# Gated per-token cross-attention with a top-one routed expert feed-forward

A Trainium2 kernel in raw Bass, and a series of changes to it. Each change is traced through the code, then its result is given.

Each engine runs its own instruction stream, and explicit semaphores alone order the streams against one another. In `slots`, two 128-token tiles per step go through projections, 16 by 16 attention for every token, the gated residual, the expert choice and a scatter of rows into `routed_rows`, with neighbouring steps overlapped. The PSUM tensors `tr`, `pr`, `so` and `qg` are written by the tensor engine and read by the vector and scalar engines, so each of their 2 KiB banks is handed over by counted waits. After the attention steps the vector engine builds a table of row blocks and their experts. `block_slots` then runs the two-layer feed-forward over those blocks through rings of eight buffers and scatters the results to `out`.

## The inputs

The reference program's inputs, by name, type and shape:

~~~text
x: float32 [8, 512, 256]
ctx_1024: float32 [8, 512, 256]
g_xattn: float32 [1]
g_ffn: float32 [1]
L0_xattn_Wq: float32 [256, 256]
L0_xattn_Wk: float32 [256, 256]
L0_xattn_Wv: float32 [256, 256]
L0_xattn_Wo: float32 [256, 256]
L0_ffn_Wg: float32 [256, 8]
L0_ffn_bg: float32 [8]
L0_ffn_W1: float32 [8, 256, 256]
L0_ffn_b1: float32 [8, 256]
L0_ffn_W2: float32 [8, 256, 256]
L0_ffn_b2: float32 [8, 256]
~~~

## The kernel

This version passes the check below.

~~~python
from contextlib import ExitStack
import concourse.bass as bass
from concourse import mybir
ALU = mybir.AluOpType
ACT = mybir.ActivationFunctionType
AX = mybir.AxisListType
F32 = mybir.dt.float32
BF16 = mybir.dt.bfloat16
I32 = mybir.dt.int32
U32 = mybir.dt.uint32
P = 128
D = 256
KC = D // P
H = 16
EPS = 1e-5
GB = 4
T8 = 8
T_DVE = 2
E = 8
DE = D + E
RING = 8
ROW = D + 4
C_ID, C_TRI, C_MASK, C_REV, C_BASE, C_TRI8 = 0, P, 2 * P, 2 * P + 8, 2 * P + 16, 2 * P + 24
C_TOK = C_TRI8 + 64
C_NUM = C_TOK + 32
C_BLK = C_NUM + E * 32
C_END = C_BLK + 4
def wait(eng, sem, value):
    if isinstance(value, int) and value <= 0:
        return
    eng.wait_ge(sem, value)
def wait_apart(eng, sem, value, passed):
    if isinstance(value, int) and value <= 0:
        return
    eng.wait_ge(sem, value)
    eng.sem_inc(passed, 1)
class Steps:
    def __init__(self, eng, sem, call, per_call):
        self.eng, self.sem, self.base, self.per, self.at = eng, sem, call * per_call, per_call, 0
    def then(self, ins, passed=None):
        ins.then_inc(self.sem, 1)
        self.at += 1
        assert self.at <= self.per
        if passed is None:
            self.eng.wait_ge(self.sem, self.base + self.at)
        else:
            wait_apart(self.eng, self.sem, self.base + self.at, passed)
def flamingo_block(nc, x, x_t, ctx_t, g_x, g_f, w_kv, w_qg, w_o, wo_t, bg, w1b, w2, b2, consts, out):
    tokens = x.shape[0]
    tiles = tokens // P
    pairs = tiles // 2
    region = P + tokens
    blocks = tiles + E - 1
    x_v = x.rearrange("(p j) d -> p j d", p=P)
    rows = nc.dram_tensor("routed_rows", (E * region, ROW), F32).ap()
    with ExitStack() as stack:
        def sb(name, shape, dt=F32):
            return stack.enter_context(nc.sbuf_tensor("sb_" + name, shape, dt))
        def ps(name, shape):
            return stack.enter_context(nc.psum_tensor("ps_" + name, shape, F32))
        def sem(name):
            return stack.enter_context(nc.semaphore(name))
        cst = sb("cst", [P, C_END])
        wkv = sb("wkv", [P, 2, KC, D])
        wqg = sb("wqg", [P, KC, DE])
        wqg_c = sb("wqg_c", [P, KC, DE])
        wo_sb = sb("wo", [P, KC, D])
        wog = sb("wog", [P, KC, DE])
        mean_w = sb("mean_w", [P, P])
        bg_sb = sb("bg", [P, E])
        w2_sb = sb("w2", [P, E, KC, D])
        b2_sb = sb("b2", [P, E, D])
        gates = sb("gates", [P, 2])
        tg = sb("tg", [P, 2])
        tri = sb("tri", [P, P], BF16)
        ones = sb("ones", [P, P], BF16)
        neg_half = sb("neg_half", [P, 2])
        x_sb = sb("x", [P, tiles, D])
        ct = sb("ct", [P, KC, 2, P])
        st = sb("st", [P, 2, 6])
        mv = sb("mv", [P, 2, 2])
        ve = sb("ve", [P, 2])
        rstd = sb("rstd", [P, 2])
        xt = sb("xt", [P, KC, 2, P])
        q_n = sb("q_n", [P, 2, D])
        xg = sb("xg", [P, pairs, 2, E])
        y_q = sb("y_q", [P, 32, H])
        y_k = sb("y_k", [P, 32, H])
        y_v = sb("y_v", [P, 32, H])
        qt = sb("qt", [P, 32, H])
        kt = sb("kt", [P, 32, H])
        vt = sb("vt", [P, 32, H])
        kb = sb("kb", [P, 32, T8, H])
        vb = sb("vb", [P, 32, T8, H])
        mx = sb("mx", [P, 2, 32])
        pe_x = sb("pe_x", [P, 2, 512])
        sm = sb("sm", [P, 2, 32])
        rs = sb("rs", [P, 2, 32])
        rt = sb("rt", [P, 2, 32])
        at = sb("at", [P, 2, GB, 4, H])
        om = sb("om", [P, 2, H, 32])
        cn = sb("cn", [P, 2, H, H])
        ot = sb("ot", [P, KC, 2, P])
        xs = sb("xs", [P, 2, ROW])
        st1 = sb("st1", [P, 2, 6])
        ve1 = sb("ve1", [P, 2])
        lg = sb("lg", [P, 2, E])
        lm = sb("lm", [P, 2])
        le = sb("le", [P, 2, E])
        lw = sb("lw", [P, 2])
        oh = sb("oh", [P, 2, E])
        oh_b = sb("oh_b", [P, 2, E], BF16)
        base = sb("base", [P, E])
        rb = sb("rb", [P, 2, E])
        tot = sb("tot", [P, 2, E])
        pos = sb("pos", [P, 2])
        pos_i = sb("pos_i", [P, 2], U32)
        pad_row = sb("pad_row", [P, ROW])
        nbm = sb("nbm", [P, E, 32])
        nb = sb("nb", [P, E])
        cmm = sb("cmm", [P, E, E])
        cum = sb("cum", [P, 2, E])
        org = sb("org", [P, E])
        fin = sb("fin", [P, E])
        past = sb("past", [P, 2, E])
        mine = sb("mine", [P, 2, E])
        at_row = sb("at_row", [P, 2, E])
        slack = sb("slack", [P, E])
        lap = sb("lap", [P, 2])
        lap_d = sb("lap_d", [P, 2, 32], BF16)
        skip = sb("skip", [P, 64])
        tab_f = sb("tab_f", [P, 2, 2, 32])
        tab_t = sb("tab_t", [P, 2, 64])
        tab = sb("tab", [P, 2, 64], I32)
        w1_sb = [sb(f"w1_{i}", [P, KC * D + KC]) for i in range(RING)]
        xb = [sb(f"xb_{i}", [P, ROW]) for i in range(RING)]
        xbn = [sb(f"xbn_{i}", [P, D]) for i in range(2)]
        xbt = [sb(f"xbt_{i}", [P, KC, P]) for i in range(2)]
        ht = [sb(f"ht_{i}", [P, KC, P]) for i in range(2)]
        yo = [sb(f"yo_{i}", [P, D]) for i in range(2)]
        yf = [sb(f"yf_{i}", [P, D]) for i in range(2)]
        tok_i = [sb(f"tok_i_{i}", [P, 1], U32) for i in range(2)]
        tr = [ps(f"tr{i}", [P, 512]) for i in range(2)]
        pr = ps("pr", [P, 1024])
        so = ps("so", [P, 1024])
        qg = ps("qg", [P, 1024])
        rank_ps = qg[:, DE:DE + 4 * E]
        cst_in, gate_in, late_in = sem("cst_in"), sem("gate_in"), sem("late_in")
        wk_in, wv_in, wq_in, wo_in = sem("wk_in"), sem("wv_in"), sem("wq_in"), sem("wo_in")
        x_in, xt_in, ct_in = sem("x_in"), sem("xt_in"), sem("ct_in")
        setup_step, consts_ok, zero_ok = sem("setup_step"), sem("consts_ok"), sem("zero_ok")
        tanh_ok, mean_done, wqg_ok = sem("tanh_ok"), sem("mean_done"), sem("wqg_ok")
        wog_done, wog_ok = sem("wog_done"), sem("wog_ok")
        passed_dve, passed_pool = sem("passed_dve"), sem("passed_pool")
        ln_step, ln_var, ln_pow, qn_done = sem("ln_step"), sem("ln_var"), sem("ln_pow"), sem("qn_done")
        q_done, k_done, v_done = sem("q_done"), sem("k_done"), sem("v_done")
        yq_out, yk_out, yv_out = sem("yq_out"), sem("yk_out"), sem("yv_out")
        qt_done, kt_done, vt_done = sem("qt_done"), sem("kt_done"), sem("vt_done")
        qt_out, kt_out, vt_out = sem("qt_out"), sem("kt_out"), sem("vt_out")
        kb_done, vb_done = sem("kb_done"), sem("vb_done")
        score_done = sem("score_done")
        max_done, sub_done, exp_done = sem("max_done"), sem("sub_done"), sem("exp_done")
        at_done, at_out = sem("at_done"), sem("at_out")
        sum_done, inv_done, rt_done = sem("sum_done"), sem("inv_done"), sem("rt_done")
        av_done = sem("av_done")
        om_done = sem("om_done")
        cn_done, ot_done, ot_out, wo_done = sem("cn_done"), sem("ot_done"), sem("ot_out"), sem("wo_done")
        res_step, res_var, res_pow = sem("res_step"), sem("res_var"), sem("res_pow")
        pick_step, oh_done, rank_done = sem("pick_step"), sem("oh_done"), sem("rank_done")
        pos_step, rank_read, pos_done = sem("pos_step"), sem("rank_read"), sem("pos_done")
        routed = sem("routed")
        pad_in = sem("pad_in")
        tab_step, tab_done = sem("tab_step"), sem("tab_done")
        lap_done, lap_spread = sem("lap_done"), sem("lap_spread")
        xb_in = [sem(f"xb_in{i}") for i in range(RING)]
        w1_in = [sem(f"w1_in{i}") for i in range(RING)]
        xbn_done, xbt_done, xbt_out = sem("xbn_done"), sem("xbt_done"), sem("xbt_out")
        h_done, gelu_done = sem("h_done"), sem("gelu_done")
        y_done, yb_done, yf_done = sem("y_done"), sem("yb_done"), sem("yf_done")
        stored = [sem(f"stored{i}") for i in range(2)]
        ident = cst[:, C_ID:C_ID + P]
        block = stack.enter_context(nc.Block())
        def slots(eng, pre, slot):
            pre()
            slot(0)
            slot(1)
            with eng.Fori(2, pairs - 1) as k:
                slot(k)
            slot(pairs - 1)
            slot(pairs)
            slot(pairs + 1)
        def has(k, shift):
            return not isinstance(k, int) or 0 <= k + shift < pairs
        def block_slots(eng, slot, skew):
            for b in range(RING):
                slot(b, b, 0)
            with eng.Fori(1, blocks // RING) as turn:
                for q in range(RING):
                    slot(RING * turn + q, q, turn)
            for b in range(blocks - blocks % RING, blocks + skew):
                slot(b, b % RING, b // RING)
        def fetch_w1(eng, b, q):
            ex = eng.value_load(tab[0:1, 1, bass.ds(b, 1)], min_val=0, max_val=E - 1)
            wait(eng, gelu_done, b - RING + 1)
            eng.dma_start(w1_sb[q][:], w1b[bass.ds(ex, 1)].rearrange("a p f -> p (a f)")).then_inc(w1_in[q], 16)
        @block.sync
        def _(sp):
            def load_x(n):
                sp.wait_ge(x_in, 16 * n)
                sp.dma_start(x_sb[:, bass.ds(2 * n, 2), :], x_v[:, bass.ds(2 * n, 2), :]).then_inc(x_in, 16)
            def load(n):
                if has(n, 1):
                    load_x(n + 1)
                sp.wait_ge(v_done, n)
                sp.dma_start(ct[:].rearrange("p a b c -> p (a b c)"),
                             ctx_t[bass.ds(n, 1)].rearrange("a p f -> p (a f)")).then_inc(ct_in, 16)
                sp.wait_ge(q_done, n)
                sp.dma_start(xt[:].rearrange("p a b c -> p (a b c)"),
                             x_t[bass.ds(n, 1)].rearrange("a p f -> p (a f)")).then_inc(xt_in, 16)
            sp.dma_start(ct[:].rearrange("p a b c -> p (a b c)"), ctx_t[0]).then_inc(ct_in, 16)
            sp.dma_start(wkv[:, 0], w_kv[:, 0]).then_inc(wk_in, 16)
            sp.dma_start(wkv[:, 1], w_kv[:, 1]).then_inc(wv_in, 16)
            sp.dma_start(wqg[:], w_qg).then_inc(wq_in, 16)
            sp.dma_start(cst[:], consts).then_inc(cst_in, 16)
            sp.dma_start(x_sb[:, 0:2, :], x_v[:, 0:2, :]).then_inc(x_in, 16)
            sp.dma_start(xt[:].rearrange("p a b c -> p (a b c)"), x_t[0]).then_inc(xt_in, 16)
            sp.dma_start(gates[:, 0:1], g_x.partition_broadcast(P)).then_inc(gate_in, 16)
            sp.dma_start(gates[:, 1:2], g_f.partition_broadcast(P)).then_inc(gate_in, 16)
            sp.dma_start(bg_sb[:], bg.partition_broadcast(P)).then_inc(gate_in, 16)
            sp.dma_start(wo_sb[:], w_o).then_inc(wo_in, 16)
            sp.dma_start(wog[:, :, 0:D], wo_t).then_inc(wo_in, 16)
            load_x(1)
            load(1)
            load(2)
            sp.wait_ge(consts_ok, 1)
            sp.dma_start(rows.rearrange("(e r) w -> r e w", e=E)[0:P],
                         pad_row[:].unsqueeze(1).broadcast_to([P, E, ROW])).then_inc(pad_in, 16)
            sp.dma_start(w2_sb[:], w2).then_inc(late_in, 16)
            sp.dma_start(b2_sb[:].rearrange("p e d -> p (e d)"), b2.partition_broadcast(P)).then_inc(late_in, 16)
            with sp.Fori(3, pairs - 1) as n:
                load(n)
            load(pairs - 1)
            sp.wait_ge(tab_done, 1)
            sp.wait_ge(routed, 32 * pairs)
            sp.wait_ge(pad_in, 16)
            def fetch(b, q, turn):
                row = sp.value_load(tab[0:1, 0, bass.ds(b, 1)], min_val=0, max_val=(E - 1) * region + tokens)
                wait(sp, yf_done, b - RING + 1)
                sp.dma_start(xb[q][:], rows[bass.ds(row, P), :]).then_inc(xb_in[q], 16)
                if not isinstance(b, int) or b >= RING:
                    fetch_w1(sp, b, q)
            block_slots(sp, fetch, 0)
            for i in range(2):
                sp.wait_ge(stored[i], 16 * ((blocks + 1 - i) // 2))
        @block.tensor
        def _(pe):
            def project(src, w, dst, width, done):
                for s in range(2):
                    for kc in range(KC):
                        last = pe.matmul(dst[:, s * 512:s * 512 + width] if width > D else dst[:, s * D:(s + 1) * D],
                                         lhsT=src[:, kc, s, :], rhs=w[:, kc, :],
                                         start=(kc == 0), stop=(kc == KC - 1))
                last.then_inc(done, 1)
            def pr_read(n, out_sem):
                if isinstance(n, int) and n < 3:
                    wait(pe, out_sem, n)
                else:
                    pe.wait_ge(res_step, 3 * (n - 3) + 1)
            def project_k(n):
                pe.wait_ge(ct_in, 16 * (n + 1))
                pr_read(n, yk_out)
                project(ct, wkv[:, 0], pr[:, 512:1024], D, k_done)
            def project_v(n):
                pr_read(n, yv_out)
                project(ct, wkv[:, 1], pr[:, 0:512], D, v_done)
            def project_q(n):
                pe.wait_ge(xt_in, 16 * (n + 1))
                wait(pe, qn_done, n)
                wait(pe, yq_out, n)
                wait(pe, rank_read, n - 2)
                project(xt, wqg_c, qg, DE, q_done)
            def transpose_y(y, bank, done):
                for g in range(GB):
                    last = pe.transpose(tr[bank][:, g * P:(g + 1) * P],
                                        y[:, T8 * g:T8 * (g + 1), :].rearrange("p t h -> p (t h)"), ident)
                last.then_inc(done, 1)
            def transpose_k(n):
                pe.wait_ge(yk_out, n + 1)
                wait(pe, qt_out, n)
                transpose_y(y_k, 0, kt_done)
            def transpose_v(n):
                pe.wait_ge(yv_out, n + 1)
                wait(pe, vt_out, n)
                wait(pe, ot_out, n - 1)
                transpose_y(y_v, 1, vt_done)
            def transpose_q(n):
                pe.wait_ge(yq_out, n + 1)
                pe.wait_ge(kt_out, n + 1)
                wait(pe, at_out, 2 * n - 1)
                transpose_y(y_q, 0, qt_done)
            def scores(n):
                pe.wait_ge(qt_out, n + 1)
                pe.wait_ge(kb_done, 2 * n + 2)
                if isinstance(n, int) and n == 0:
                    pe.wait_ge(zero_ok, 1)
                wait(pe, om_done, 2 * n)
                for s in range(2):
                    for g in range(GB):
                        for c in range(4):
                            i = (g * 4 + c) * 2 + s
                            q = s * 512 + g * P
                            last = pe.matmul(so[32 * c:32 * c + H, q:q + P], lhsT=qt[:, i, :],
                                             rhs=kb[:, i, :, :].rearrange("p t j -> p (t j)"),
                                             start=True, stop=True)
                    last.then_inc(score_done, 1)
            def transpose_a(n, more):
                for s in range(2):
                    pe.wait_ge(exp_done, 2 * n + s + 1)
                    if more:
                        pe.wait_ge((kt_out, vt_out)[s], n + 2)
                    elif s == 1:
                        pe.wait_ge(ot_out, n)
                    for g in range(GB):
                        last = pe.transpose(tr[s][:, g * P:(g + 1) * P],
                                            pe_x[:, s, g * P:(g + 1) * P], ident)
                    last.then_inc(at_done, 1)
            def values(n, s):
                pe.wait_ge(vb_done, n + 1)
                pe.wait_ge(at_out, 2 * n + s + 1)
                for g in range(GB):
                    for c in range(4):
                        i = (g * 4 + c) * 2 + s
                        q = s * 512 + g * P
                        last = pe.matmul(so[32 * c:32 * c + H, q:q + P], lhsT=at[:, s, g, c, :],
                                         rhs=vb[:, i, :, :].rearrange("p t h -> p (t h)"),
                                         start=True, stop=True)
                last.then_inc(av_done, 1)
            def transpose_o(n):
                pe.wait_ge(cn_done, n + 1)
                for kc in range(KC):
                    for s in range(2):
                        q = (kc * 2 + s) * P
                        last = pe.transpose(tr[1][:, q:q + P],
                                            cn[:, s, 8 * kc:8 * kc + 8, :].rearrange("p h i -> p (h i)"), ident)
                last.then_inc(ot_done, 1)
            def project_o(n, more):
                pe.wait_ge(ot_out, n + 1)
                if more:
                    pe.wait_ge(yv_out, n + 3)
                    pe.wait_ge(yk_out, n + 3)
                project(ot, wog, pr, DE, wo_done)
            def ranks(n):
                pe.wait_ge(oh_done, n + 1)
                rhs = oh_b[:].rearrange("p s e -> p (s e)")
                pe.matmul(rank_ps[:, 0:2 * E], lhsT=tri[:], rhs=rhs, start=True, stop=True)
                pe.matmul(rank_ps[:, 2 * E:4 * E], lhsT=ones[:], rhs=rhs, start=True, stop=True).then_inc(rank_done, 1)
            def slot(k):
                more = has(k, 1)
                if isinstance(k, int) and k == 1:
                    pe.wait_ge(consts_ok, 1)
                if more:
                    project_k(k + 1)
                if has(k, 0):
                    scores(k)
                if has(k, -2):
                    ranks(k - 2)
                if has(k, -1):
                    transpose_o(k - 1)
                if isinstance(k, int) and k == 0:
                    pe.wait_ge(wog_ok, 1)
                if more:
                    project_v(k + 1)
                    transpose_k(k + 1)
                    project_q(k + 1)
                    transpose_v(k + 1)
                if has(k, -1):
                    project_o(k - 1, more)
                if has(k, 0):
                    transpose_a(k, more)
                if more:
                    transpose_q(k + 1)
                if has(k, 0):
                    values(k, 0)
                    values(k, 1)
            def pre():
                pe.wait_ge(wk_in, 16)
                project_k(0)
                pe.wait_ge(wq_in, 16)
                pe.wait_ge(zero_ok, 1)
                for kc in range(KC):
                    last = pe.matmul(qg[:, 0:DE], lhsT=mean_w[:], rhs=wqg[:, kc, :], start=(kc == 0), stop=(kc == KC - 1))
                last.then_inc(mean_done, 1)
                pe.wait_ge(wv_in, 16)
                project_v(0)
                pe.wait_ge(cst_in, 16)
                transpose_k(0)
                pe.wait_ge(wqg_ok, 1)
                project_q(0)
                transpose_v(0)
                pe.wait_ge(wo_in, 32)
                for hc in range(KC):
                    for kc in range(KC):
                        last = pe.matmul(pr[:, hc * E:(hc + 1) * E], lhsT=wo_sb[:, kc, hc * P:(hc + 1) * P],
                                         rhs=wqg_c[:, kc, D:DE], start=(kc == 0), stop=(kc == KC - 1))
                last.then_inc(wog_done, 1)
                transpose_q(0)
            slots(pe, pre, slot)
            def transpose_b(b, i):
                pe.wait_ge(xbn_done, b + 1)
                wait(pe, xbt_out, b - 1)
                for kc in range(KC):
                    last = pe.transpose(tr[i][:, kc * P:(kc + 1) * P], xbn[i][:, kc * P:(kc + 1) * P], ident)
                last.then_inc(xbt_done, 1)
            def layer1(b, q, turn):
                i = q % 2
                pe.wait_ge(xbt_out, b + 1)
                pe.wait_ge(w1_in[q], 16 * (turn + 1))
                wait(pe, gelu_done, b - 1)
                for ic in range(KC):
                    for kc in range(KC):
                        last = pe.matmul(pr[:, 512 * i + ic * P:512 * i + (ic + 1) * P],
                                         lhsT=w1_sb[q][:, kc * D + ic * P:kc * D + (ic + 1) * P],
                                         rhs=xbt[i][:, kc, :], start=(kc == 0), stop=(kc == KC - 1))
                last.then_inc(h_done, 1)
            def layer2(b, i):
                ex = pe.value_load(tab[0:1, 1, bass.ds(b, 1)], min_val=0, max_val=E - 1)
                pe.wait_ge(gelu_done, b + 1)
                wait(pe, yb_done, b - 1)
                for ic in range(KC):
                    last = pe.matmul(so[:, 512 * i:512 * i + D], lhsT=ht[i][:, ic, :],
                                     rhs=w2_sb[:, bass.ds(ex, 1), ic, :].rearrange("p a d -> p (a d)"),
                                     start=(ic == 0), stop=(ic == KC - 1))
                last.then_inc(y_done, 1)
            pe.wait_ge(late_in, 32)
            pe.wait_ge(tab_done, 1)
            pe.wait_ge(lap_done, 1)
            pe.matmul(qg[:, 0:64], lhsT=ones[:], rhs=lap_d[:].rearrange("p a b -> p (a b)"),
                      start=True, stop=True).then_inc(lap_spread, 1)
            transpose_b(0, 0)
            transpose_b(1, 1)
            def expert_slot(b, q, turn):
                i = q % 2
                known = isinstance(b, int)
                if not known or b < blocks:
                    layer1(b, q, turn)
                if not known or b > 0:
                    layer2(b - 1, 1 - i)
                if not known or b + 2 < blocks:
                    transpose_b(b + 2, i)
            block_slots(pe, expert_slot, 1)
        @block.scalar
        def _(act):
            def scale_q(n):
                act.wait_ge(q_done, n + 1)
                act.wait_ge(ln_pow, n + 1)
                wait(act, yq_out, n)
                for s in range(2):
                    last = act.activation(q_n[:, s, :], qg[:, 512 * s:512 * s + D], ACT.Copy, scale=rstd[:, s:s + 1])
                last.then_inc(qn_done, 1)
            def copy_qt(n):
                act.wait_ge(qt_done, n + 1)
                wait(act, score_done, 2 * n)
                act.copy(qt[:].rearrange("p a b -> p (a b)"), tr[0][:]).then_inc(qt_out, 1)
            def copy_kt(n):
                act.wait_ge(kt_done, n + 1)
                wait(act, kb_done, 2 * n)
                act.copy(kt[:].rearrange("p a b -> p (a b)"), tr[0][:]).then_inc(kt_out, 1)
            def copy_vt(n):
                act.wait_ge(vt_done, n + 1)
                wait(act, vb_done, n)
                act.copy(vt[:].rearrange("p a b -> p (a b)"), tr[1][:]).then_inc(vt_out, 1)
            def spread(dst, src, first, end):
                for t in range(first, end):
                    last = act.activation(dst[:, :, t, :], src[:], ACT.Copy, scale=cst[:, C_MASK + t:C_MASK + t + 1])
                return last
            def spread_k(n, first, end):
                if first == T_DVE:
                    wait(act, score_done, 2 * n)
                    act.wait_ge(kt_out, n + 1)
                last = spread(kb, kt, first, end)
                if end == T8:
                    last.then_inc(kb_done, 1)
            def spread_v(n):
                wait(act, av_done, 2 * n)
                act.wait_ge(vt_out, n + 1)
                spread(vb, vt, 0, T8).then_inc(vb_done, 1)
            def exps(n, s):
                act.wait_ge(sub_done, 2 * n + s + 1)
                act.activation(pe_x[:, s, :], pe_x[:, s, :], ACT.Exp, scale=float(H) ** -0.5).then_inc(exp_done, 1)
            def copy_at(n, s):
                act.wait_ge(at_done, 2 * n + s + 1)
                wait(act, av_done, 2 * n)
                act.copy(at[:, s].rearrange("p g c i -> p (g c) i"),
                         tr[s][:].rearrange("p (q w) -> p q w", w=32)[:, :, 0:H]).then_inc(at_out, 1)
            def copy_ot(n):
                act.wait_ge(ot_done, n + 1)
                wait(act, wo_done, n)
                act.copy(ot[:].rearrange("p a b c -> p (a b c)"), tr[1][:]).then_inc(ot_out, 1)
            def slot(k):
                more = has(k, 1)
                if has(k, 0):
                    spread_v(k)
                    exps(k, 0)
                if has(k, -1):
                    copy_ot(k - 1)
                if has(k, 0):
                    exps(k, 1)
                if more:
                    copy_kt(k + 1)
                    spread_k(k + 1, T_DVE, 4)
                    scale_q(k + 1)
                    copy_vt(k + 1)
                    spread_k(k + 1, 4, 6)
                if has(k, 0):
                    copy_at(k, 0)
                    copy_at(k, 1)
                if more:
                    spread_k(k + 1, 6, 7)
                    copy_qt(k + 1)
                    spread_k(k + 1, 7, T8)
            def pre():
                copy_kt(0)
                spread_k(0, T_DVE, 5)
                scale_q(0)
                spread_k(0, 5, T8)
                copy_vt(0)
                copy_qt(0)
                act.wait_ge(gate_in, 48)
                act.activation(tg[:], gates[:], ACT.Tanh).then_inc(tanh_ok, 1)
            slots(act, pre, slot)
            def expert_slot(b, q, turn):
                i = q % 2
                known = isinstance(b, int)
                if not known or b < blocks:
                    act.wait_ge(h_done, b + 1)
                    wait(act, y_done, b - 1)
                    for ic in range(KC):
                        last = act.activation(ht[i][:, ic, :], pr[:, 512 * i + ic * P:512 * i + (ic + 1) * P], ACT.Gelu,
                                              bias=w1_sb[q][:, KC * D + ic:KC * D + ic + 1])
                    last.then_inc(gelu_done, 1)
                if not known or b + 2 < blocks:
                    copy_xbt(b + 2, i)
                if known and b + 3 < RING:
                    fetch_w1(act, b + 3, b + 3)
            def copy_xbt(b, i):
                act.wait_ge(xbt_done, b + 1)
                wait(act, h_done, b - 1)
                act.copy(xbt[i][:].rearrange("p a b -> p (a b)"), tr[i][:, 0:KC * P]).then_inc(xbt_out, 1)
            act.wait_ge(tab_done, 1)
            for b in range(3):
                fetch_w1(act, b, b)
            copy_xbt(0, 0)
            copy_xbt(1, 1)
            block_slots(act, expert_slot, 0)
        @block.vector
        def _(dve):
            def stats_x(n):
                step = Steps(dve, ln_step, n, 2)
                dve.wait_ge(x_in, 16 * (n + 1))
                wait(dve, ln_pow, n)
                for s in range(2):
                    last = dve.bn_stats(st[:, s, :], x_sb[:, bass.ds(2 * n + s, 1), :].rearrange("p a d -> p (a d)"))
                step.then(last, passed_dve)
                for s in range(2):
                    last = dve.bn_aggr(mv[:, s, :], st[:, s, :])
                step.then(last)
                dve.tensor_scalar(ve[:], mv[:, :, 1], EPS, None, ALU.add).then_inc(ln_var, 1)
            def turn_k(n):
                dve.wait_ge(k_done, n + 1)
                wait(dve, kt_done, n)
                dve.transpose(y_k[:].rearrange("p t h -> p h t"),
                              pr[:, 512:1024].rearrange("p (s h i) -> p h s i", s=2, h=H)).then_inc(yk_out, 1)
            def turn_v(n):
                dve.wait_ge(v_done, n + 1)
                wait(dve, vt_done, n)
                dve.transpose(y_v[:].rearrange("p t j -> p j t"),
                              pr[:, 0:512].rearrange("p (s h j) -> p j s h", s=2, h=H)).then_inc(yv_out, 1)
            def turn_q(n):
                dve.wait_ge(qn_done, n + 1)
                dve.tensor_copy(xg[:, bass.ds(n, 1)].rearrange("p a s e -> p (a s) e"),
                                qg[:].rearrange("p (s c) -> p s c", s=2)[:, :, D:DE])
                wait(dve, qt_done, n)
                dve.transpose(y_q[:].rearrange("p t h -> p h t"),
                              q_n[:].rearrange("p s (h i) -> p h s i", h=H)).then_inc(yq_out, 1)
            def spread_k(n):
                dve.wait_ge(kt_out, n + 1)
                wait(dve, score_done, 2 * n)
                for t in range(T_DVE):
                    last = dve.tensor_scalar(kb[:, :, t, :], kt[:], cst[:, C_MASK + t:C_MASK + t + 1], None, ALU.mult)
                last.then_inc(kb_done, 1)
            def shift(n, s):
                dve.wait_ge(score_done, 2 * n + s + 1)
                sv = so[:, 512 * s:512 * (s + 1)].rearrange("p (t j) -> p t j", j=H)
                dve.tensor_reduce(mx[:, s, :], sv, AX.X, ALU.max).then_inc(max_done, 1)
                wait(dve, at_done, 2 * n)
                dve.wait_ge(max_done, 2 * n + s + 1)
                dve.tensor_tensor(pe_x[:, s, :].rearrange("p (t j) -> p t j", j=H), sv,
                                  mx[:, s, :].unsqueeze(2).broadcast_to([P, 32, H]), ALU.subtract).then_inc(sub_done, 1)
            def sums(n, s):
                dve.wait_ge(exp_done, 2 * n + s + 1)
                dve.tensor_reduce(sm[:, s, :], pe_x[:, s, :].rearrange("p (t j) -> p t j", j=H), AX.X, ALU.add).then_inc(sum_done, 1)
            def invert(n):
                dve.wait_ge(sum_done, 2 * n + 2)
                dve.reciprocal(rs[:], sm[:]).then_inc(inv_done, 1)
                dve.wait_ge(inv_done, n + 1)
                wait(dve, cn_done, n)
                dve.transpose(rt[:].rearrange("p s t -> p (s t)"), rs[:].rearrange("p s t -> p (s t)")).then_inc(rt_done, 1)
            def turn_o(n, s):
                wait(dve, cn_done, n)
                dve.wait_ge(av_done, 2 * n + s + 1)
                dve.transpose(om[:, s], so[:, 512 * s:512 * (s + 1)].rearrange("p (t h) -> p h t", h=H)).then_inc(om_done, 1)
            def residual(n):
                step = Steps(dve, res_step, n, 3)
                dve.wait_ge(wo_done, n + 1)
                wait(dve, routed, 32 * n)
                pr_s = pr[:].rearrange("p (s c) -> p s c", s=2)
                dve.scalar_tensor_tensor(xs[:, :, 0:D], pr_s[:, :, 0:D], tg[:, 0:1],
                                         x_sb[:, bass.ds(2 * n, 2), :], ALU.mult, ALU.add)
                step.then(dve.scalar_tensor_tensor(lg[:], pr_s[:, :, D:DE], tg[:, 0:1],
                                                   xg[:, bass.ds(n, 1)].rearrange("p a s e -> p (a s) e"), ALU.mult, ALU.add))
                for s in range(2):
                    last = dve.bn_stats(st1[:, s, :], xs[:, s, 0:D])
                step.then(last, passed_dve)
                for s in range(2):
                    last = dve.bn_aggr(xs[:, s, D:D + 2], st1[:, s, :])
                step.then(last)
                dve.tensor_scalar(ve1[:], xs[:, :, D + 1], EPS, None, ALU.add).then_inc(res_var, 1)
                dve.tensor_copy(xs[:, :, D + 2], cst[:, bass.ds(C_TOK + 2 * n, 2)])
            def wide(ap):
                return ap.unsqueeze(1).broadcast_to([P, 2, E])
            def deep(ap):
                return ap.unsqueeze(2).broadcast_to([P, 2, E])
            def pick(n):
                step = Steps(dve, pick_step, n, 4)
                dve.wait_ge(res_pow, n + 1)
                for s in range(2):
                    last = dve.scalar_tensor_tensor(lg[:, s, :], lg[:, s, :], xs[:, s, D + 1:D + 2],
                                                    bg_sb[:], ALU.mult, ALU.add)
                step.then(last)
                step.then(dve.tensor_reduce(lm[:], lg[:], AX.X, ALU.max))
                for s in range(2):
                    last = dve.scalar_tensor_tensor(le[:, s, :], lg[:, s, :], lm[:, s:s + 1], cst[:, C_REV:C_REV + E],
                                                    ALU.is_equal, ALU.mult)
                step.then(last)
                step.then(dve.tensor_reduce(lw[:], le[:], AX.X, ALU.max))
                wait(dve, rank_done, n)
                dve.tensor_tensor(oh[:], le[:], deep(lw[:]), ALU.is_equal)
                dve.tensor_tensor(oh_b[:], le[:], deep(lw[:]), ALU.is_equal).then_inc(oh_done, 1)
            def read_ranks(n):
                dve.wait_ge(rank_done, n + 1)
                dve.tensor_copy(tot[:].rearrange("p s e -> p (s e)"), rank_ps[:, 2 * E:4 * E])
                dve.tensor_tensor(rb[:], rank_ps[:, 0:2 * E].rearrange("p (s e) -> p s e", s=2), wide(base[:]),
                                  ALU.add).then_inc(rank_read, 1)
            def place(n):
                step = Steps(dve, pos_step, n, 3)
                dve.wait_ge(rank_read, n + 1)
                dve.tensor_tensor(rb[:, 1, :], rb[:, 1, :], tot[:, 0, :], ALU.add)
                step.then(dve.tensor_tensor(base[:], base[:], tot[:, 0, :], ALU.add))
                dve.tensor_tensor(rb[:], rb[:], oh[:], ALU.mult)
                step.then(dve.tensor_tensor(base[:], base[:], tot[:, 1, :], ALU.add))
                step.then(dve.tensor_reduce(pos[:], rb[:], AX.X, ALU.add))
                dve.tensor_copy(pos_i[:], pos[:]).then_inc(pos_done, 1)
            def slot(k):
                more = has(k, 1)
                if more:
                    stats_x(k + 1)
                    turn_k(k + 1)
                if has(k, 0):
                    shift(k, 0)
                if has(k, -2):
                    read_ranks(k - 2)
                if has(k, 0):
                    shift(k, 1)
                if more:
                    turn_v(k + 1)
                if has(k, 0):
                    sums(k, 0)
                if has(k, -2):
                    place(k - 2)
                if has(k, 0):
                    sums(k, 1)
                    invert(k)
                if more:
                    turn_q(k + 1)
                    spread_k(k + 1)
                if has(k, -1):
                    residual(k - 1)
                if has(k, 0):
                    turn_o(k, 0)
                if has(k, -1):
                    pick(k - 1)
                if has(k, 0):
                    turn_o(k, 1)
            def pre():
                step = Steps(dve, setup_step, 0, 3)
                dve.memset(neg_half[:], -0.5)
                dve.memset(ones[:], 1.0)
                dve.memset(mean_w[:], 1.0 / D)
                dve.memset(xs[:], 0.0)
                dve.memset(tab_f[:], 0.0)
                dve.memset(pad_row[:], 0.0)
                step.then(dve.memset(so[:], 0.0))
                dve.memset(pad_row[:, D + 2:D + 3], 2.0 * tokens)
                dve.sem_inc(zero_ok, 1)
                turn_k(0)
                dve.wait_ge(wq_in, 16)
                dve.wait_ge(mean_done, 1)
                dve.tensor_tensor(wqg_c[:], wqg[:], qg[:, 0:DE].unsqueeze(1).broadcast_to([P, KC, DE]),
                                  ALU.subtract).then_inc(wqg_ok, 1)
                stats_x(0)
                turn_v(0)
                dve.wait_ge(cst_in, 16)
                spread_k(0)
                turn_q(0)
                dve.tensor_copy(tri[:], cst[:, C_TRI:C_TRI + P])
                step.then(dve.tensor_copy(base[:], cst[:, C_BASE:C_BASE + E]))
                dve.sem_inc(consts_ok, 1)
                dve.wait_ge(wo_in, 32)
                dve.wait_ge(wog_done, 1)
                dve.tensor_copy(wog[:, :, D:DE], pr[:, 0:KC * E].rearrange("p (c e) -> p c e", c=KC)).then_inc(wog_ok, 1)
                dve.wait_ge(gate_in, 48)
                dve.wait_ge(tanh_ok, 1)
            slots(dve, pre, slot)
            step = Steps(dve, tab_step, 0, 15)
            step.then(dve.tensor_tensor(nbm[:], base[:].unsqueeze(2).broadcast_to([P, E, 32]),
                                        cst[:, C_NUM:C_NUM + E * 32].rearrange("p (e m) -> p e m", e=E), ALU.is_gt))
            step.then(dve.tensor_reduce(nb[:], nbm[:], AX.X, ALU.add))
            dve.scalar_tensor_tensor(org[:], nb[:], float(P), cst[:, C_BASE:C_BASE + E], ALU.mult, ALU.add)
            step.then(dve.tensor_tensor(cmm[:], nb[:].unsqueeze(1).broadcast_to([P, E, E]),
                                        cst[:, C_TRI8:C_TRI8 + 64].rearrange("p (a b) -> p a b", a=E), ALU.mult))
            step.then(dve.tensor_reduce(cum[:, 0, :], cmm[:], AX.X, ALU.add))
            dve.tensor_scalar(fin[:], base[:], -float(P), None, ALU.add)
            def block_number(half, times_p):
                at_c = C_BLK + 2 * half + times_p
                return cst[:, at_c:at_c + 1]
            for half in range(2):
                dve.tensor_scalar(past[:, half], cum[:, 0, :], block_number(half, 0), None, ALU.is_le)
            dve.scalar_tensor_tensor(org[:], cum[:, 0, :], -float(P), org[:], ALU.mult, ALU.add)
            step.then(dve.tensor_tensor(cum[:, 1, :], cum[:, 0, :], nb[:], ALU.subtract))
            dve.tensor_tensor(slack[:], org[:], fin[:], ALU.subtract)
            dve.tensor_reduce(tab_f[:, 1, :, 0], past[:], AX.X, ALU.add)
            for half in range(2):
                dve.scalar_tensor_tensor(at_row[:, half], org[:], block_number(half, 1), fin[:], ALU.add, ALU.min)
                last = dve.scalar_tensor_tensor(mine[:, half], cum[:, 1, :], block_number(half, 0), past[:, half],
                                                ALU.is_le, ALU.subtract)
            step.then(last)
            step.then(dve.tensor_tensor(at_row[:], at_row[:], mine[:], ALU.mult))
            dve.tensor_reduce(tab_f[:, 0, :, 0], at_row[:], AX.X, ALU.add)
            step.then(dve.tensor_scalar(tab_f[:, 1, :, 0], tab_f[:, 1, :, 0], float(E - 1), None, ALU.min))
            step.then(dve.transpose(tab_t[:].rearrange("p a b -> p (a b)"), tab_f[:].rearrange("p a h b -> p (a h b)")))
            step.then(dve.tensor_copy(tab[:], tab_t[:]))
            dve.sem_inc(tab_done, 1)
            for half in range(2):
                last = dve.scalar_tensor_tensor(past[:, half], slack[:], block_number(half, 1), mine[:, half],
                                                ALU.add, ALU.mult)
            step.then(last)
            step.then(dve.tensor_reduce(lap[:], past[:], AX.X, ALU.add))
            for half in range(2):
                last = dve.tensor_scalar(lap_d[:, half], cst[:, C_ID:C_ID + 32], lap[:, half:half + 1], None, ALU.mult)
            last.then_inc(lap_done, 1)
            dve.wait_ge(lap_spread, 1)
            step.then(dve.tensor_scalar(skip[:], qg[:, 0:64], block_number(0, 0), 2.0 * tokens, ALU.is_gt, ALU.mult))
            def norm_b(b, q, turn):
                i = q % 2
                dve.wait_ge(xb_in[q], 16 * (turn + 1))
                wait(dve, xbt_done, b - 1)
                dve.tensor_scalar(xbn[i][:], xb[q][:, 0:D], xb[q][:, D:D + 1], xb[q][:, D + 1:D + 2],
                                  ALU.subtract, ALU.mult).then_inc(xbn_done, 1)
            def finish(b, q, nth):
                i = q % 2
                ex = dve.value_load(tab[0:1, 1, bass.ds(b, 1)], min_val=0, max_val=E - 1)
                dve.wait_ge(y_done, b + 1)
                wait(dve, stored[i], 16 * nth)
                dve.tensor_tensor(yo[i][:], so[:, 512 * i:512 * i + D],
                                  b2_sb[:, bass.ds(ex, 1), :].rearrange("p a d -> p (a d)"), ALU.add).then_inc(yb_done, 1)
                dve.tensor_tensor(tok_i[i][:], xb[q][:, D + 2:D + 3], skip[:, bass.ds(b, 1)], ALU.add)
                dve.wait_ge(yb_done, b + 1)
                dve.scalar_tensor_tensor(yf[i][:], yo[i][:], tg[:, 1:2], xb[q][:, 0:D], ALU.mult, ALU.add).then_inc(yf_done, 1)
            dve.wait_ge(late_in, 32)
            for b in range(3):
                norm_b(b, b, 0)
            def expert_slot(b, q, turn):
                known = isinstance(b, int)
                if not known or b + 3 < blocks:
                    norm_b(b + 3, (q + 3) % RING, turn + (q + 3) // RING)
                if not known or b > 0:
                    finish(b - 1, (q - 1) % RING, RING // 2 * turn + (q - 1) // 2)
            block_slots(dve, expert_slot, 1)
        @block.gpsimd
        def _(pool):
            def pow_x(n):
                pool.wait_ge(ln_var, n + 1)
                wait(pool, qn_done, n)
                pool.tensor_tensor(rstd[:], ve[:], neg_half[:], ALU.pow).then_inc(ln_pow, 1)
            def pow_x1(n):
                pool.wait_ge(res_var, n + 1)
                pool.tensor_tensor(xs[:, :, D + 1], ve1[:], neg_half[:], ALU.pow).then_inc(res_pow, 1)
            def divide(n):
                pool.wait_ge(rt_done, n + 1)
                pool.wait_ge(om_done, 2 * n + 2)
                wait(pool, ot_done, n)
                for s in range(2):
                    last = pool.tensor_tensor(cn[:, s], om[:, s, :, 0:H],
                                              rt[:, s, 0:H].unsqueeze(1).broadcast_to([P, H, H]), ALU.mult)
                last.then_inc(cn_done, 1)
            def route(n):
                pool.wait_ge(pos_done, n + 1)
                wait_apart(pool, res_pow, n + 1, passed_pool)
                for s in range(2):
                    pool.indirect_dma_start(rows, bass.IndirectOffsetOnAxis(ap=pos_i[:, s:s + 1], axis=0),
                                            xs[:, s, :], None).then_inc(routed, 16)
            def slot(k):
                if has(k, -1):
                    divide(k - 1)
                if has(k, 1):
                    pow_x(k + 1)
                if has(k, -2):
                    route(k - 2)
                if has(k, -1):
                    pow_x1(k - 1)
            def pre():
                pool.wait_ge(zero_ok, 1)
                pow_x(0)
            slots(pool, pre, slot)
            def store(b, q, turn):
                i = q % 2
                wait_apart(pool, yf_done, b + 1, passed_pool)
                pool.indirect_dma_start(out, bass.IndirectOffsetOnAxis(ap=tok_i[i][:, 0:1], axis=0),
                                        yf[i][:], None, bounds_check=tokens - 1, oob_is_err=False).then_inc(stored[i], 16)
            block_slots(pool, store, 0)
def kernel(x, ctx_1024, g_xattn, g_ffn, L0_xattn_Wq, L0_xattn_Wk, L0_xattn_Wv, L0_xattn_Wo, L0_ffn_Wg,
           L0_ffn_bg, L0_ffn_W1, L0_ffn_b1, L0_ffn_W2, L0_ffn_b2):
    import concourse.bacc as bacc
    import numpy as np
    from concourse.bass_utils import run_bass_kernel_spmd
    a = {k: np.asarray(v) for k, v in locals().items() if k in (
        "x", "ctx_1024", "g_xattn", "g_ffn", "L0_xattn_Wq", "L0_xattn_Wk", "L0_xattn_Wv", "L0_xattn_Wo",
        "L0_ffn_Wg", "L0_ffn_bg", "L0_ffn_W1", "L0_ffn_b1", "L0_ffn_W2", "L0_ffn_b2")}
    shape = a["x"].shape
    tokens = shape[0] * shape[1]
    tiles = tokens // P
    pairs = tiles // 2
    region = P + tokens
    def chunked(w):
        return np.moveaxis(w.reshape(w.shape[:-2] + (KC, P, w.shape[-1])), -3, -2)
    ctx_t = a["ctx_1024"].reshape(P, pairs, 2, KC, P).transpose(1, 4, 3, 2, 0).reshape(pairs, P, KC * 2 * P)
    x_t = a["x"].reshape(P, pairs, 2, KC, P).transpose(1, 4, 3, 2, 0).reshape(pairs, P, KC * 2 * P)
    w_kv = np.stack([chunked(a[f"L0_xattn_W{n}"].T) for n in "kv"], axis=1)
    w_qg = chunked(np.concatenate([a["L0_xattn_Wq"].T, a["L0_ffn_Wg"]], axis=1))
    w1 = chunked(a["L0_ffn_W1"]).reshape(E, P, KC * D)
    b1 = a["L0_ffn_b1"].reshape(E, KC, P).transpose(0, 2, 1)
    w1b = np.concatenate([w1, b1], axis=2)
    w2 = chunked(a["L0_ffn_W2"]).transpose(1, 0, 2, 3)
    p = np.arange(P)
    consts = np.zeros((P, C_END), np.float32)
    consts[:, C_ID:C_ID + P] = np.eye(P)
    consts[:, C_TRI:C_TRI + P] = p[:, None] < p[None, :]
    consts[:, C_MASK:C_MASK + T8] = (p[:, None] // H) == np.arange(T8)[None, :]
    consts[:, C_REV:C_REV + E] = E - np.arange(E)
    consts[:, C_BASE:C_BASE + E] = region * np.arange(E) + P
    consts[:, C_TRI8:C_TRI8 + E * E] = (np.arange(E)[None, :] <= np.arange(E)[:, None]).reshape(-1)
    consts[:, C_TOK:C_TOK + tiles] = tiles * p[:, None] + np.arange(tiles)[None, :]
    consts[:, C_NUM:C_NUM + E * 32] = (region * np.arange(E)[:, None] + P + P * np.arange(32)[None, :]).reshape(-1)
    consts[:, C_BLK:C_BLK + 4] = np.stack([p, P * p, p + 32, P * (p + 32)], axis=1)
    ins = {
        "x_in": a["x"].reshape(tokens, D), "xt_in_": x_t, "ctx_in": ctx_t, "gx_in": a["g_xattn"], "gf_in": a["g_ffn"],
        "wkv_in": w_kv, "wqg_in": w_qg, "wo_in_": chunked(a["L0_xattn_Wo"]),
        "wot_in": chunked(a["L0_xattn_Wo"].T), "bg_in": a["L0_ffn_bg"], "w1_in_": w1b,
        "w2_in": w2, "b2_in": a["L0_ffn_b2"].reshape(-1), "consts_in": consts,
    }
    ins = {k: np.ascontiguousarray(v) for k, v in ins.items()}
    nc = bacc.Bacc("TRN2", target_bir_lowering=False, num_devices=1)
    aps = [nc.dram_tensor(k, v.shape, mybir.dt.from_np(v.dtype), kind="ExternalInput").ap() for k, v in ins.items()]
    out = nc.dram_tensor("out_rows", (tokens, D), F32, kind="ExternalOutput").ap()
    flamingo_block(nc, *aps, out)
    r = run_bass_kernel_spmd(nc, [ins], core_ids=[0])
    return r.results[0]["out_rows"].reshape(shape)
~~~

## The check

Each version is built for the chip and then run in the instruction-level simulator with its race detector on. The run must end, and the outputs must be finite and agree with the reference within bounds. A version can fail by a data race (a PSUM bank conflict among them), a semaphore race, a deadlock, NaN or inf, wrong values, a read of memory that it has not written, or a refusal by the build. The simulator fills memory that was never written with NaN and refuses most reads of bytes that still belong to an earlier tile.

## Change 1, to the kernel above

~~~diff
--- before.py
+++ after.py
@@ -303,8 +303,8 @@
                 pe.wait_ge(kb_done, 2 * n + 2)
                 if isinstance(n, int) and n == 0:
                     pe.wait_ge(zero_ok, 1)
-                wait(pe, om_done, 2 * n)
-                for s in range(2):
+                for s in range(2):
+                    wait(pe, om_done, 2 * n - 1 + s if not isinstance(n, int) or n > 0 else 0)
                     for g in range(GB):
                         for c in range(4):
                             i = (g * 4 + c) * 2 + s
~~~

In `scores`, the single wait on `om_done` for `2 * n` becomes a wait before each half, for `2 * n - 1` ahead of the first half and `2 * n` ahead of the second. Two things are to be checked: whether `turn_o`'s read of `so[:, 0:512]` is complete when `om_done` reaches `2 * n - 1`, and whether the matmuls of each half write only the `so` bank that its wait covers.

`turn_o(n, s)` is one transpose that reads `so[:, 512 * s:512 * (s + 1)]` and carries `.then_inc(om_done, 1)` itself. The vector `slot(k)` issues `turn_o(k, 0)`, `pick(k - 1)`, then `turn_o(k, 1)`, so pair m brings `om_done` to 2m + 1 and then to 2m + 2. With m = n - 1 the counts are 2n - 1 and 2n. Reaching 2n - 1 therefore means that the read of `so[:, 0:512]` is complete. For n = 0 the value is 0, `wait` returns, and `zero_ok` still covers the memset of `so`.

`so` has 1024 fp32 columns in two banks of 512. Each half writes from `q = s * 512 + g * P` with g from 0 to 3: columns 0 to 511 for s = 0, columns 512 to 1023 for s = 1. While the first 16 matmuls fill the first bank, `turn_o(n - 1, 1)` reads only the second. The other 16 start at 2n, after that read. The `shift` reads ended before `values(n - 1, s)` wrote, through `sub_done`, `exp_done`, `at_done` and `at_out`.

Verdict: it passes the check.

Result: the version passed the check.

## Change 2, to the kernel above

This one passes the check and is taken as given; a later change starts from it.

~~~diff
--- before.py
+++ after.py
@@ -145,6 +145,7 @@
         so = ps("so", [P, 1024])
         qg = ps("qg", [P, 1024])
         rank_ps = qg[:, DE:DE + 4 * E]
+        wog_ps = qg[:, DE + 4 * E:DE + 6 * E]
         cst_in, gate_in, late_in = sem("cst_in"), sem("gate_in"), sem("late_in")
         wk_in, wv_in, wq_in, wo_in = sem("wk_in"), sem("wv_in"), sem("wq_in"), sem("wo_in")
         x_in, xt_in, ct_in = sem("x_in"), sem("xt_in"), sem("ct_in")
~~~

## Change 3, on top of change 2

~~~diff
--- before.py
+++ after.py
@@ -359,6 +359,7 @@
                 more = has(k, 1)
                 if isinstance(k, int) and k == 1:
                     pe.wait_ge(consts_ok, 1)
+                    pe.wait_ge(wog_ok, 1)
                 if more:
                     project_k(k + 1)
                 if has(k, 0):
@@ -367,8 +368,6 @@
                     ranks(k - 2)
                 if has(k, -1):
                     transpose_o(k - 1)
-                if isinstance(k, int) and k == 0:
-                    pe.wait_ge(wog_ok, 1)
                 if more:
                     project_v(k + 1)
                     transpose_k(k + 1)
@@ -401,7 +400,7 @@
                 pe.wait_ge(wo_in, 32)
                 for hc in range(KC):
                     for kc in range(KC):
-                        last = pe.matmul(pr[:, hc * E:(hc + 1) * E], lhsT=wo_sb[:, kc, hc * P:(hc + 1) * P],
+                        last = pe.matmul(wog_ps[:, hc * E:(hc + 1) * E], lhsT=wo_sb[:, kc, hc * P:(hc + 1) * P],
                                          rhs=wqg_c[:, kc, D:DE], start=(kc == 0), stop=(kc == KC - 1))
                 last.then_inc(wog_done, 1)
                 transpose_q(0)
@@ -577,9 +576,10 @@
                 dve.transpose(y_v[:].rearrange("p t j -> p j t"),
                               pr[:, 0:512].rearrange("p (s h j) -> p j s h", s=2, h=H)).then_inc(yv_out, 1)
             def turn_q(n):
-                dve.wait_ge(qn_done, n + 1)
+                dve.wait_ge(q_done, n + 1)
                 dve.tensor_copy(xg[:, bass.ds(n, 1)].rearrange("p a s e -> p (a s) e"),
                                 qg[:].rearrange("p (s c) -> p s c", s=2)[:, :, D:DE])
+                dve.wait_ge(qn_done, n + 1)
                 wait(dve, qt_done, n)
                 dve.transpose(y_q[:].rearrange("p t h -> p h t"),
                               q_n[:].rearrange("p s (h i) -> p h s i", h=H)).then_inc(yq_out, 1)
@@ -718,7 +718,7 @@
                 dve.sem_inc(consts_ok, 1)
                 dve.wait_ge(wo_in, 32)
                 dve.wait_ge(wog_done, 1)
-                dve.tensor_copy(wog[:, :, D:DE], pr[:, 0:KC * E].rearrange("p (c e) -> p c e", c=KC)).then_inc(wog_ok, 1)
+                dve.tensor_copy(wog[:, :, D:DE], wog_ps.rearrange("p (c e) -> p c e", c=KC)).then_inc(wog_ok, 1)
                 dve.wait_ge(gate_in, 48)
                 dve.wait_ge(tanh_ok, 1)
             slots(dve, pre, slot)
~~~

The gate-weight product moves from `pr` to `wog_ps`, the tensor engine's `wog_ok` wait moves to slot 1, and `turn_q` copies `xg` after `q_done`. Two things are to be checked: whether accesses to the shared `qg` bank by the `wog_ps` matmuls, `scale_q` and `turn_q` are ordered wherever they conflict, and whether `wog[:, :, D:DE]` is written before `project_o(0)` reads it.

`wog_ps` is columns 296 to 311 of `qg`. A bank holds 512 fp32 columns, so it shares the first bank with the `turn_q` copy, which reads columns 256 to 263 and 768 to 775. In `pre` the tensor engine issues `project_q(0)`, `transpose_v(0)` and then the `wog_ps` matmuls; the last vector instruction it has waited for is `turn_v(0)`, through `yv_out`. On the vector engine `turn_q(0)` follows `turn_v(0)` and `spread_k(0)`, and its copy waits for `q_done` at 1, an increment made ahead of those matmuls. Neither waits for the other, so a write and a read can meet in one bank.

`scale_q(0)` reads that bank too, unordered against both. After `kt_out` it stands behind three activations of `spread_k(0, T_DVE, 5)`, the copy behind two shorter `tensor_scalar` instructions, so of the two reads the copy is likely to run first and to be the one met clashing with the matmuls.

At the second place, the slot 1 wait on `wog_ok` precedes `project_o(0)` in that slot, so the gate columns are written by then.

Verdict: it fails with a data race.

Result: the version failed with a data race.

~~~text
PsumBankConflict: PSUM bank conflict (core 0): DVE READ(ps_qg) and the earlier PE WRITE(ps_qg) both use PSUM bank 6, partitions 0-31, and nothing orders them: the earlier instruction is PE instruction #26 and engine DVE is only synchronized with PE instructions through #18. Two engines may not access one 2048-byte PSUM bank within the same 32-partition quadrant at the same time, reads included and whether or not their bytes overlap (here partitions 0-127 on PE and 0-127 on DVE): the bank is one single-ported RAM per partition and the hardware does not arbitrate. On trn2 the NEFF runs to completion and NRT reports TRAINIUM_NC_ERROR_TYPE_PSUM_COLLISION (NRT_EXEC_COMPLETED_WITH_ERR, code 1004), a colliding read can return corrupted data and a colliding Activation or DVE write is mostly dropped; measured for every pairing of a PE write, an Activation read or write and a DVE read or write in one block, clean across quadrants and across banks. Order the two with a semaphore wait, or put them on different banks. (neuron-cc's scheduler fences such pairs, in a pass concourse does not run; Tile serializes the accesses to each PSUM bank.)
[cut]
~~~

## Change 4, to the kernel above

~~~diff
--- before.py
+++ after.py
@@ -576,9 +576,10 @@
                 dve.transpose(y_v[:].rearrange("p t j -> p j t"),
                               pr[:, 0:512].rearrange("p (s h j) -> p j s h", s=2, h=H)).then_inc(yv_out, 1)
             def turn_q(n):
-                dve.wait_ge(qn_done, n + 1)
+                dve.wait_ge(q_done, n + 1)
                 dve.tensor_copy(xg[:, bass.ds(n, 1)].rearrange("p a s e -> p (a s) e"),
                                 qg[:].rearrange("p (s c) -> p s c", s=2)[:, :, D:DE])
+                dve.wait_ge(qn_done, n + 1)
                 wait(dve, qt_done, n)
                 dve.transpose(y_q[:].rearrange("p t h -> p h t"),
                               q_n[:].rearrange("p s (h i) -> p h s i", h=H)).then_inc(yq_out, 1)
~~~

In `turn_q`, the copy from `qg` into `xg` now waits on `q_done`, and the `qn_done` wait moves to just before the transpose of `q_n`. Two things are to be checked: whether the copy and `scale_q` may read `qg` with no order between them, and whether `project_q` overwrites `qg` only after both reads are complete.

`qg` has 1024 fp32 columns, two banks of 512. `scale_q(n)` reads columns 0 to 255 and 512 to 767; the copy in `turn_q(n)` reads columns 256 to 263 and 768 to 775. Both touch both banks on all 128 partitions. The copy now waits for `q_done`, as `scale_q` does. `scale_q(0)` also waits for `ln_pow`, which traces back to `stats_x(0)`, ahead of the copy on the vector queue. The copy's last word from the scalar engine is `kt_out`, from `copy_kt(0)`, ahead of `scale_q(0)`. Neither read is ordered against the other. The Trainium skill's PSUM page counts two engines reading one bank and quadrant together as a collision, disjoint columns included, and reports wrong data from such reads.

`project_q(n + 1)` waits for `qn_done` and `yq_out` at n + 1. The first follows `scale_q(n)`; the second comes from the transpose queued behind the copy. The overwrite is held back from both reads, but the reads themselves can collide, already at n = 0.

Verdict: it fails with a data race.

Result: the version failed with a data race.

~~~text
PsumBankConflict: PSUM bank conflict (core 0): Activation READ(ps_qg) and the earlier DVE READ(ps_qg) both use PSUM bank 6, partitions 0-31, and nothing orders them: the earlier instruction is DVE instruction #19 and engine Activation is only synchronized with DVE instructions through #15. Two engines may not access one 2048-byte PSUM bank within the same 32-partition quadrant at the same time, reads included and whether or not their bytes overlap (here partitions 0-127 on DVE and 0-127 on Activation): the bank is one single-ported RAM per partition and the hardware does not arbitrate. On trn2 the NEFF runs to completion and NRT reports TRAINIUM_NC_ERROR_TYPE_PSUM_COLLISION (NRT_EXEC_COMPLETED_WITH_ERR, code 1004), a colliding read can return corrupted data and a colliding Activation or DVE write is mostly dropped; measured for every pairing of a PE write, an Activation read or write and a DVE read or write in one block, clean across quadrants and across banks. Order the two with a semaphore wait, or put them on different banks. (neuron-cc's scheduler fences such pairs, in a pass concourse does not run; Tile serializes the accesses to each PSUM bank.)
[cut]
~~~
